# A change to a kernel

A Trainium2 kernel in raw Bass. Each change is traced through the code before it is run; then its result is given, and at the end why.

## The inputs

The reference program's inputs, by name, type and shape:

~~~text
x: float32 [3125, 16]
src: int32 [103125]
dst: int32 [103125]
edge_attr_13: float32 [103125, 13]
edge_type_8: int32 [103125]
L0_gnn_edge_emb: float32 [8, 256]
L0_gnn_w_ih: float32 [48, 16]
L0_gnn_w_hh: float32 [48, 16]
L0_gnn_b_ih: float32 [48]
L0_gnn_b_hh: float32 [48]
L1_gnn_fnet_w1: float32 [13, 32]
L1_gnn_fnet_b1: float32 [32]
L1_gnn_fnet_w2: float32 [32, 256]
L1_gnn_fnet_b2: float32 [256]
L1_gnn_gru_w_ih: float32 [48, 16]
L1_gnn_gru_w_hh: float32 [48, 16]
L1_gnn_gru_b_ih: float32 [48]
L1_gnn_gru_b_hh: float32 [48]
L2_gnn_W1: float32 [8, 16, 16]
L2_gnn_root1: float32 [16, 16]
L2_gnn_b1: float32 [16]
L2_gnn_W2: float32 [8, 16, 16]
L2_gnn_root2: float32 [16, 16]
L2_gnn_b2: float32 [16]
L3_gnn_W1: float32 [16, 64]
L3_gnn_b1: float32 [64]
L3_gnn_W2: float32 [64, 64]
L3_gnn_b2: float32 [64]
L3_gnn_W3: float32 [64, 16]
L3_gnn_b3: float32 [16]
~~~

## The kernel

This version passes the check below. Parts that the changes do not touch are left out, as marked.

~~~python
import concourse.bass as bass
from concourse import mybir
from contextlib import ExitStack
P = 128
N = 3125
E = 103125
F = 16
R = 8
A = 13
H1 = 32
H3 = 64
Q = 25
PN = N // Q
C = 24
NI = 17
J = 2 * NI * C
EP = P * J
ZROW = EP
G = 4
NG = C // G
MATVEC_GROUPS = 2
HI, LO = 98, 32
S = 9
PARTS = ((0, 9), (9, 8), (17, 8))
CX = 16
ROUND = 1.5 * 2 ** 23
KT = 102
T = 5
GRU = 4 * F
# ... lines 30 to 36 stand in the diff
    ACT = mybir.ActivationFunctionType
    X = mybir.AxisListType.X
    ctx = ExitStack()
    with ctx:
        def sb(name, shape, dt=f32):
            return ctx.enter_context(nc.sbuf_tensor(name, shape, dt))
        def sem(name):
            return ctx.enter_context(nc.semaphore(name))
        table16 = nc.dram_tensor("table16", (N, F), f32).ap()
        tableR = nc.dram_tensor("tableR", (N * R, F), f32).ap()
        table64 = nc.dram_tensor("table64", (N, H3), f32).ap()
        sums16 = nc.dram_tensor("sums16", (EP + 1, F), f32).ap()
        sums64 = nc.dram_tensor("sums64", (EP + 1, H3), f32).ap()
        counts = nc.dram_tensor("counts", (HI * LO,), f32).ap()
        keys = nc.dram_tensor("keys", (J, P), f16).ap()
# ... lines 52 to 56 left out
        typed = sb("typed", [P, J], i32)
        keeps = sb("keeps", [P, 2 * NI, F, 1 + C], bf16)
        norm = sb("norm", [P, J])
# ... lines 60 to 62 left out
        run2 = sb("run2", [P, 2, H3 * (1 + C)])
        flat2 = sb("flat2", [P, 2, C * H3])
# ... lines 65 to 74 left out
        hot_src = [hot_src2[:, h, :].bitcast(f8) for h in range(2)]
        pick = sb("pick", [P, CX, S])
        rmask = sb("rmask", [P, CX, R])
        attr2 = sb("attr2", [P, 2, C * P])
        hid = [attr2[0:3 * H1 + 1, h, 0:C * P // 2].bitcast(bf16) for h in range(2)]
# ... lines 80 to 86 stand in the diff
        ones = sb("ones", [P, P])
        hi_i = sb("hi_i", [P, HI], bf16)
        lo_i = sb("lo_i", [P, LO], bf16)
        pn_i = sb("pn_i", [P, PN])
        q_i = sb("q_i", [P, Q])
        part_i = sb("part_i", [P, 3])
        carry_p = sb("carry_p", [P, PN])
# ... lines 94 to 99 stand in the diff
        zero_b = sb("zero_b", [P, HI], bf16)
        dhi = sb("dhi", [P, J], bf16)
        dlo = sb("dlo", [P, J], bf16)
        def part(buf, n):
            return buf[:, :, :].rearrange("p a b -> p (a b)")[:, n * J:(n + 1) * J]
# ... lines 105 to 110 left out
        hot_hi = [hot[h][:, 0:C * HI].rearrange("p (c n) -> p c n", c=C) for h in range(2)]
        hot_lo = [hot[h][:, C * HI:C * (HI + LO)].rearrange("p (c n) -> p c n", c=C) for h in range(2)]
# ... lines 113 to 126 left out
        def by_slot(name, n, k=1):
            whole = sb(name, [P, k * Q * n])
# ... lines 129 to 146 stand in the diff
        wn23 = sb("wn23", [3 * H1 + 1, 3, F * F], bf16)
        wg1 = sb("wg1", [2 * F + 2, GRU])
        wr1 = sb("wr1", [F + 1, TAB + F])
        wr2 = sb("wr2", [F + 1, TAB + F])
        wc1 = sb("wc1", [F + 1, H3])
        wc2 = sb("wc2", [H3 + 1, H3])
        wc3 = sb("wc3", [H3, F])
# ... lines 154 to 165 stand in the diff
        keys_ps = ps[0:KT, 0:1024].rearrange("a (k e) -> a k e", e=P)
        def slots_ps(p, g):
# ... lines 168 to 174 stand in the diff
        s_const = sem("s_const")
# ... lines 176 to 182 stand in the diff
        s_endidx = sem("s_endidx")
        s_out_in, s_out = sem("s_out_in"), sem("s_out")
# ... lines 185 to 192 left out
        e_x3 = sem("e_x3")
        e_hot = [sem(f"e_hot{h}") for h in range(2)]
# ... lines 195 to 200 left out
        e_attr = [sem(f"e_attr{h}") for h in range(2)]
        e_hid_in = [sem(f"e_hid_in{h}") for h in range(2)]
        e_hid_ps = sem("e_hid_ps")
        e_hid = sem("e_hid")
# ... lines 205 to 209 left out
        k_b = [sem(f"k_b{h}") for h in range(2)]
        k_hot = sem("k_hot")
        k_stored = [sem(f"k_stored{h}") for h in range(2)]
        NB = 2 * NI
        class Pass:
            def __init__(self, table, index, sums, width, kind, gx, groups, before, typed_w=None):
                self.table, self.index, self.sums, self.width = table, index, sums, width
                self.kind, self.gx, self.ng, self.typed_w = kind, gx, groups, typed_w
# ... lines 218 to 238 stand in the diff
                     (tableR, typed, sums16, F, "norm", 3, 5, 2),
                     (table16, src, sums16, F, "plain", 4, 4, None),
                     (table64, src, sums64, H3, "plain", 4, 0, None),
                     (table16, src, sums16, F, "plain", 4, 4, None)):
            PASSES.append(Pass(*args[:7], PASSES[-1] if PASSES else None, args[7]))
        hist_in, hist_used = sem("hist_in"), sem("hist_used")
# ... lines 245 to 257 left out
        def steps(eng, count, body):
            body(0, True, False)
            with eng.Fori(1, count - 1) as t:
                body(t, False, False)
            body(count - 1, False, True)
# ... lines 263 to 266 left out
        def _(sp):
            sp.dma_start(x[:, :, :].rearrange("p q f -> p (q f)"),
                         x_in.rearrange("(p q) f -> p (q f)", q=Q)).then_inc(s_x, 16)
            sp.dma_start(wt[:, :], w_type).then_inc(s_x, 16)
            window = bass.AP(tensor=dst_in.tensor, offset=0, ap=[[J, P], [1, J + 2]])
# ... lines 272 to 290 stand in the diff
            def turn(first):
                if not first:
                    sp.sem_inc(s_turn["sp"], 1)
            def hot_load(p, b, h):
                sp.dma_start(hot_src2[:, h, 0:p.cx * 3 * P // 2],
                             hots[bass.ds(b, 1), :, (CX - p.cx) * 3 * P // 2:].rearrange("b p n -> p (b n)")).then_inc(e_hot[h], 16)
            def keys_load(b, h):
                at = keys.rearrange("j e -> (j e)")
                fro = at[bass.ds(b * (C * P) + (C - CX) * P, CX * P)].rearrange("(a n) -> a n", a=1)
                sp.dma_start(keys_b[h], fro.broadcast_to([P, CX * P])).then_inc(k_b[h], 16)
            def edge_pass(p):
                w = p.width
                sums = p.sums[0:EP, :].rearrange("(p j) f -> p (j f)", p=P)
# ... lines 304 to 321 stand in the diff
                        if p.kind == "matvec" and not final:
                            sp.wait_ge(e_w, t * (2 * NG) + (p.net_at + (h + 1) * NG))
# ... lines 324 to 337 stand in the diff
                                attr_load(t * 2 + (h + 2), h)
                            sp.wait_ge(e_hid3, t * 2 + (h + 1))
                            turn(first)
                            for k in range(4):
                                sp.dma_start(
                                    hiddens[bass.ds(t * 2 + h, 1), :, :, k, :].rearrange("b d i n -> (b i) d n"),
                                    hid3[h][k * H1:(k + 1) * H1, :, :]).then_inc(e_hid_stored[h], 16)
                        sp.wait_ge(e_flat, t * 2 + (p.blocks + h + 1))
                        sp.dma_start(sums[:, bass.ds((t * 2 + h) * (C * w), C * w)],
                                     flat[h][:, 0:C * w]).then_inc(e_stored[h], 16)
                steps(sp, NI, body)
                if p.number == 0:
                    for h in range(2):
                        sp.wait_ge(k_stored[h], 16 * NI)
                        sp.wait_ge(e_hid_stored[h], 64 * NI)
# ... lines 353 to 358 left out
            sp.dma_start(counts.rearrange("(a b) -> a b", b=LO), cnt[:, :]).then_inc(s_cnt, 16)
# ... lines 360 to 368 left out
            sp.wait_ge(s_zero, 32)
# ... lines 370 to 379 stand in the diff
                               pattern=[[1, P]], channel_multiplier=-1).then_inc(s_const, 1)
            pool.affine_select(out=above[:, :], in_=ones[:, :], compare_op=ALU.is_gt, fill=0.0, base=0,
                               pattern=[[-1, P]], channel_multiplier=1).then_inc(s_const, 1)
            pool.iota(hi_i[:, :], pattern=[[1, HI]], base=0, channel_multiplier=0,
                      allow_small_or_imprecise_dtypes=True).then_inc(s_const, 1)
            pool.iota(lo_i[:, :], pattern=[[1, LO]], base=0, channel_multiplier=0,
                      allow_small_or_imprecise_dtypes=True).then_inc(s_const, 1)
            pool.iota(pn_i[:, :], pattern=[[1, PN]], base=0, channel_multiplier=0,
                      allow_small_or_imprecise_dtypes=True).then_inc(s_const, 1)
            pool.iota(q_i[:, :], pattern=[[1, Q]], base=0, channel_multiplier=0,
                      allow_small_or_imprecise_dtypes=True).then_inc(s_const, 1)
            pool.iota(part_i[:, :], pattern=[[P, 3]], base=0, channel_multiplier=1,
                      allow_small_or_imprecise_dtypes=True).then_inc(s_const, 1)
            for p in PASSES:
                pool.wait_ge(s_tab, 16 * (p.number + 1))
                def body(t, first, final):
                    for h in range(2):
                        pool.wait_ge(e_slots, t * 2 + (p.blocks + h + 1))
                        if not first:
                            pool.sem_inc(s_turn["pool"], 1)
                        for c in range(p.cp):
                            pool.indirect_dma_start(
                                out=rows[h][:, c, 0:p.width], out_offset=None, in_=p.table[:, :],
                                in_offset=bass.IndirectOffsetOnAxis(ap=slot[h][:, c:c + 1], axis=0)
                            ).then_inc(e_got[h], 16)
# ... lines 405 to 408 left out
                for h in range(2):
                    pool.wait_ge(e_stored[h], 16 * (p.steps + NI))
# ... lines 411 to 416 left out
        def _(act):
# ... lines 418 to 422 left out
            def edge_pass(p):
                w = p.width
                def body(t, first, final):
                    for h in range(2):
                        if p.number == 0:
# ... lines 428 to 434 stand in the diff
                                n = p.type_at + h * p.ng + g
                                act.wait_ge(e_turned, t * (2 * p.ng) + (n + 1))
# ... lines 437 to 443 stand in the diff
                            act.wait_ge(e_stored[h], (t + p.steps) * 16)
                        nc.scalar.activation(
                            flat[h][:, 0:C * w].rearrange("p (j f) -> p f j", f=w),
                            run[h][:, 0:w, 1:1 + C], ACT.Copy).then_inc(e_flat, 1)
                steps(act, NI, body)
            def product(l):
                def body(g, first, final):
                    act.wait_ge(l_turned, g + (l.at + 1))
                    if not first:
                        act.wait_ge(l_made, g + l.at)
                    nc.scalar.activation(lt5[0:l.k, :, :], tr_ps[0:l.k, 0:T, 0:PN], ACT.Copy).then_inc(l_left, 1)
                steps(act, T, body)
            def root():
                activate(col[:, 1, :], col[:, 0, :], ACT.Sqrt)
            def gru(l):
# ... lines 459 to 469 stand in the diff
            root()
            edge_pass(PASSES[1])
            gru(L_gru[1])
            edge_pass(PASSES[2])
# ... lines 474 to 484 left out
            edge_pass(PASSES[6])
            product(L_gcn[1])
            product(L_gcn[2])
            edge_pass(PASSES[7])
# ... lines 489 to 495 stand in the diff
                    if not first:
                        pe.sem_inc(s_turn["pe"], 1)
                    for k in range(T):
                        i = nc.tensor.transpose(tr_ps[0:l.k, k, 0:PN], st5[:, k, 0:l.k], ident[0:PN, 0:PN])
                    i.then_inc(l_turned, 1)
                    pe.wait_ge(l_left, g + (l.at + 1))
                    if not first:
                        pe.sem_inc(s_turn["pe"], 1)
                        pe.wait_ge(l_copied, g + l.at)
                        pe.sem_inc(s_turn["pe"], 1)
                    for k in range(T):
                        i = nc.tensor.matmul(lin_ps[:, k, 0:l.n], lt5[0:l.k, k, :], l.w[:, :],
                                             start=True, stop=True)
                    i.then_inc(l_made, 1)
                steps(pe, T, body)
            def carries(p):
                pe.wait_ge(e_last, p.number + 1)
# ... lines 513 to 517 left out
                i.then_inc(e_carried, 1)
# ... lines 519 to 562 stand in the diff
                                                 start=(k == 0), stop=(k == 8), skip_group_check=True)
                            k += 1
# ... lines 565 to 570 stand in the diff
                    if h == 0:
                        picks(p, t, 1, g, first)
                    elif not final:
                        picks(p, t + 1, 0, g, first)
                def typed_part(t, h, g, first):
                    n = h * p.ng + g
                    pe.wait_ge(e_by_type, t * (2 * p.ng) + (p.type_at + n + 1))
                    turn(first)
                    if reused(t, p.type_at + n, 2):
                        pe.wait_ge(e_left, t * (2 * p.ng) + (p.type_at + n - 1))
# ... lines 581 to 587 stand in the diff
                    pe.wait_ge(e_left, t * (2 * p.ng) + (p.type_at + n + 1))
# ... lines 589 to 595 stand in the diff
                    n = p.net_at + h * NG + g
                    if g == 0:
                        pe.wait_ge(e_hid_in[h], (t + (p.attr_at + 1)) * 16)
                        turn(first)
# ... lines 600 to 602 left out
                    for c in range(G):
                        at = (g * G + c) * P
                        for d in range(3):
                            i = nc.tensor.matmul(edge_w[g % 2][:, c * F * F:(c + 1) * F * F], hid[h][:, at:at + P],
                                                 wn23[:, d, :], start=(d == 0), stop=(d == 2), skip_group_check=True)
# ... lines 608 to 613 stand in the diff
                                    next_picks(t, h, g // 2, first, final)
                                edge_matrices(t, h, g, first)
                        else:
                            for g in range(p.ng):
                                next_picks(t, h, g, first, final)
                                if p.is_typed:
                                    typed_part(t, h, g, first)
                                    if g:
                                        typed_product(t, h, g - 1, first)
# ... lines 623 to 628 stand in the diff
            for k in range(J // KT):
                i = nc.tensor.transpose(keys_ps[:, k, :], src_p[:, k * KT:(k + 1) * KT], ident[:, :])
            i.then_inc(k_out, 1)
            for n in range(2):
                pe.wait_ge(s_rows_in, n + 1)
                nc.tensor.matmul(misc_ps[:, 0:P], spread[:, :], ident[:, :], start=True,
                                 stop=True).then_inc(s_rows, 1)
            pe.wait_ge(s_rows_in, 3)
# ... lines 637 to 645 stand in the diff
            carries(PASSES[0])
            product(L_gru[0])
            for k in (1, 2):
                pick_pass(PASSES[k])
                carries(PASSES[k])
# ... lines 651 to 666 left out
        def _(dve):
# ... lines 668 to 684 left out
            def chained_steps(count, body):
                at = chain["n"]
# ... lines 687 to 701 left out
            def product(l, bias=True):
                def body(g, first, final):
                    if not first:
                        dve.wait_ge(l_turned, g + l.at)
                    V.tensor_scalar(st5[:, :, 0:l.k], state[:, bass.ds(g * T, T), 0:l.k], 1.0, None,
                                    ALU.mult).then_inc(l_staged, 1)
                    dve.wait_ge(l_made, g + (l.at + 1))
                    V.tensor_scalar(lin[:, bass.ds(g * T, T), 0:l.n], lin_ps[:, 0:T, 0:l.n], 1.0, None,
                                    ALU.mult).then_inc(l_copied, 1)
                steps(dve, T, body)
                dve.wait_ge(l_copied, l.at + T)
# ... lines 713 to 715 left out
            def masks(p, b):
                at = b * C + p.cp
# ... lines 718 to 726 left out
            def pick_mult(p, t, h, g, u):
                n = h * p.ng + g
                c0 = g * p.gx
                o = products(p, u)[:, 0:p.gx * S * F].rearrange("p (c q f) -> p c q f", c=p.gx, q=S)
                dve.wait_ge(e_picks, t * (2 * p.ng) + (p.pick_at + n + 1))
# ... lines 732 to 734 left out
            def pick_sum(p, t, h, g, u):
                n = h * p.ng + g
                c0 = p.cp + g * p.gx
                dve.wait_ge(e_picked, t * (2 * p.ng) + (p.pick_at + n + 1))
                sums_of[u] = mark(V.tensor_reduce(
                    rows[h][:, c0:c0 + p.gx, 0:F],
                    prods[u % 3][:, 0:p.gx * S * F].rearrange("p (c q f) -> p c f q", c=p.gx, q=S), X, ALU.add))
            def spread_types(p, t, h, g, u):
                n = h * p.ng + g
                c0 = g * p.gx
# ... lines 745 to 751 stand in the diff
            def pick_block(p, t, h):
                for g in range(p.ng):
# ... lines 754 to 759 left out
                if p.is_typed:
                    spread_types(p, t, h, p.ng - 2, p.ng - 2)
                    spread_types(p, t, h, p.ng - 1, p.ng - 1)
                    dve.wait_ge(e_by_type, t * (2 * p.ng) + (p.type_at + (h + 1) * p.ng))
# ... lines 764 to 775 left out
            def edge_pass(p, extra=None):
# ... lines 777 to 783 left out
                def body(t, first, final):
                    for h in range(2):
                        nt, nh = (t, 1) if h == 0 else (t + 1, 0)
                        more = p.ng and not (final and h == 1)
# ... lines 788 to 797 left out
                        if p.cp:
                            dve.wait_ge(e_got[h], t * (16 * p.cp) + (p.got_at + 16 * p.cp))
                        cols = C
# ... lines 801 to 811 stand in the diff
                        elif p.kind == "norm":
                            link(V.tensor_tensor(
                                m[:, 0:w, 1:1 + cols], rows[h][:, 0:cols, 0:w].rearrange("p j f -> p f j"),
                                norm[:, bass.ds((t * 2 + h) * C, cols)].unsqueeze(1).broadcast_to([P, w, cols]), ALU.mult))
# ... lines 816 to 847 left out
                V.tensor_tensor(msg2[:, 0, 0:Q * w].rearrange("p (q f) -> p q f", f=w),
                                run[1][:, 0:w, C].unsqueeze(1).broadcast_to([P, Q, w]),
                                carry_q[:, :].unsqueeze(2).broadcast_to([P, Q, w]), ALU.mult).then_inc(e_last, 1)
            def split(v):
                left = v
                for d in range(3):
                    link(V.tensor_copy(x3[:, d, :, :], left))
                    if d < 2:
                        link(V.tensor_tensor(x3r[:, :, :], left, x3[:, d, :, :], ALU.subtract))
                        left = x3r[:, :, :]
                dve.sem_inc(e_x3, 1)
# ... lines 859 to 863 left out
            def node_sums(p, o):
                w = p.width
                dve.wait_ge(e_ends, 16 * Q * (p.number + 1))
                dve.wait_ge(e_carried, p.number + 1)
# ... lines 868 to 871 left out
            def inverse_root():
                dve.sem_inc(s_act_in, 1)
# ... lines 874 to 888 left out
            def gru(l, h_in, h_out):
# ... lines 890 to 892 left out
                dve.sem_inc(s_act_in, 1)
# ... lines 894 to 901 left out
            dve.wait_ge(s_x, 32)
# ... lines 903 to 910 stand in the diff
            link(V.tensor_scalar(srcf, slot_of[:, :], float(PARTS[2][0]), None, ALU.is_ge))
            for behind, (q0, _), (q1, _) in ((src_t, *PARTS[0:2]), (srcf, *PARTS[1:3])):
                link(V.scalar_tensor_tensor(src_p, behind, float(P), src_p, ALU.mult, ALU.add))
                link(V.scalar_tensor_tensor(slot_of[:, :], behind, float(q0 - q1), slot_of[:, :], ALU.mult, ALU.add))
            dve.sem_inc(k_in, 1)
# ... lines 916 to 951 left out
            dve.sem_inc(s_rows_in, 1)
            dve.wait_ge(s_rows, 3)
            link(V.tensor_copy(carry2[:, :, :], misc_ps[:, 256:256 + 2 * R].rearrange("p (a r) -> p a r", a=2)))
            for r in range(R):
                link(V.tensor_scalar(fwd[:, :], mfirst[:, :], carry2[:, 0, r:r + 1], None, ALU.mult))
                link(V.scalar_tensor_tensor(fwd[:, :], mlast[:, :], carry2[:, 1, r:r + 1], fwd[:, :], ALU.mult, ALU.add))
                link(V.scalar_tensor_tensor(fwd[:, :], typ[:, :], float(r), fwd[:, :], ALU.is_equal, ALU.mult))
# ... lines 959 to 980 stand in the diff
                for d in range(3):
                    i = V.tensor_copy(hid3[h][:, d, :], relu)
                    if d < 2:
# ... lines 984 to 990 stand in the diff
            link(V.tensor_tensor_scan(cum[:, :], ones[0:PN, 0:Q], deg[:, :], 0.0, ALU.mult, ALU.add))
            dve.sem_inc(s_rows_in, 1)
# ... lines 993 to 1001 left out
            inverse_root()
# ... lines 1003 to 1009 stand in the diff
            link(V.tensor_tensor(wn2r[:, :], wn2r[:, :], wn23[:, 1, :], ALU.subtract))
            link(V.tensor_copy(wn23[:, 2, :], wn2r[:, :]))
            x_, y_, lin_ = x[:, :, :], y[:, :, :], lin[:, :, :]
# ... lines 1013 to 1017 left out
            dve.sem_inc(s_tab_in, 1)
            split(x_)
            for k, h_in in ((1, x_), (2, y_)):
# ... lines 1021 to 1024 left out
                if k == 1:
                    dve.sem_inc(s_tab_in, 1)
# ... lines 1027 to 1030 left out
            for k in range(2):
# ... lines 1032 to 1034 left out
                dve.sem_inc(s_tab_in, 1)
# ... lines 1036 to 1042 left out
            dve.sem_inc(s_act_in, 1)
            activated()
            link(V.tensor_reduce(col[:, 0, :], tmp2[:, :, 0:F], X, ALU.add))
            dve.sem_inc(s_act_in, 1)
# ... lines 1047 to 1051 left out
            dve.sem_inc(s_tab_in, 1)
# ... lines 1053 to 1060 left out
            dve.sem_inc(s_tab_in, 1)
# ... lines 1062 to 1069 left out
            dve.sem_inc(s_tab_in, 1)
# ... lines 1071 to 1077 left out
            dve.sem_inc(s_out_in, 1)
def kernel(**inputs):
# ... lines 1080 to 1100 left out
    def by_out(w):
        return w.reshape(-1, F, F).transpose(0, 2, 1).reshape(-1, F * F)
    attr = np.concatenate([a["edge_attr_13"], np.zeros((pad, A), np.float32)])
    arrays = {
        "x": a["x"],
# ... lines 1106 to 1112 stand in the diff
        "b_net1": np.concatenate([a["L1_gnn_fnet_b1"]] * 4).reshape(P, 1),
        "w_net2": by_out(np.concatenate([a["L1_gnn_fnet_w2"]] * 3 + [a["L1_gnn_fnet_b2"][None]])),
# ... lines 1115 to 1120 stand in the diff
        "w_gcn2": np.concatenate([a["L3_gnn_W2"], a["L3_gnn_b2"][None]]),
        "w_gcn3": a["L3_gnn_W3"],
        "b_gcn3": a["L3_gnn_b3"],
# ... lines 1124 to 1126 left out
    args = [nc.dram_tensor(k, v.shape, mybir.dt.from_np(v.dtype), kind="ExternalInput").ap() for k, v in arrays.items()]
# ... lines 1128 to 1130 left out
~~~

## The check

Each version is built for the chip and then run in the instruction-level simulator with its race detector on. The run must end, and the outputs must be finite and agree with the reference within bounds. A version can fail by a data race, a semaphore race, a deadlock, NaN or inf, wrong values, a read of memory that it has not written, or a refusal by the build. The simulator fills memory that was never written with NaN and refuses most reads of bytes that still belong to an earlier tile. The race detector takes semaphore waits and drains, with what follows from them, as order. Queue order serves between TensorE's matmuls and transposes, except in the row-tile case below; on another engine it does not order a compute instruction's write after an earlier compute instruction's read, whatever the distance. It also counts as data races, when nothing orders them, two engines on one PSUM bank and 32-partition quadrant, reads included; two matmuls from different row tiles of one tiling mode into one bank and quadrant; and two Pool instructions in which different Q7 cores both read or both write the same 16 partitions, the cores being counted from each operand's start partition. A wait on an engine's compute instruction covers its earlier compute instructions. Most reads of SBUF or PSUM bytes last written under another tensor's name are refused, padding included.

## Change 1, to the kernel above

~~~diff
--- before.py
+++ after.py
@@ -30,7 +30,7 @@
 TAB = R * F
 EPS = 1e-5
 def build(nc, x_in, src_in, dst_in, typ_in, attr_in, w_type, w_gru0, w_net1, b_net1, w_net2, w_gru1, w_rel1,
-          w_rel2, w_rel1s, w_rel2s, w_gcn1, w_gcn2, w_gcn3, b_gcn3, out):
+          w_rel2, w_type_s, w_rel1s, w_rel2s, w_gcn1, w_gcn2, w_gcn3, b_gcn3, out):
     f32, i32, bf16 = mybir.dt.float32, mybir.dt.int32, mybir.dt.bfloat16
     f16, f8 = mybir.dt.float16, mybir.dt.float8e4
     ALU = mybir.AluOpType
@@ -80,7 +80,7 @@
         prod = sb("prod", [P, G, F, F])
         prods = [prod[:, :, :, :].rearrange("p a b c -> p (a b c)")] + [
             msg2[:, h, F * (1 + C):F * (1 + C) + G * F * F] for h in range(2)]
-        relu = prod[:, 0:3, :, :].rearrange("p a b c -> p (a b c)")
+        relu = run2[:, 0, F * (1 + C):F * (1 + C) + C * P // 4]
         ident = sb("ident", [P, P])
         below = sb("below", [P, P])
         above = sb("above", [P, P])
@@ -94,6 +94,8 @@
         carry_q = sb("carry_q", [P, Q])
         by_type = attr2[:, 0, 0:CX * TAB].rearrange("p (c r f) -> p c r f", c=CX, r=R)
         by_type_t = [attr2[:, 1, 512 * k:512 * (k + 1)] for k in range(2)]
+        by_type0 = flat2[:, 0, C * F:C * F + 9 * TAB].rearrange("p (c r f) -> p c r f", c=9, r=R)
+        by_type0_t = [flat2[:, 1, C * F + 3 * P * k:C * F + 3 * P * (k + 1)] for k in range(2)]
         keys_b = [attr2[:, h, 2048:2048 + CX * P // 2].bitcast(f16) for h in range(2)]
         keys_t = sb("keys_t", [KT, J // KT, P], f16)
         spread = sb("spread", [P, P])
@@ -129,18 +131,18 @@
             return [whole[0:PN, i * Q * n:(i + 1) * Q * n].rearrange("p (q n) -> p q n", n=n) for i in range(k)], whole
         (ends,), ends_all = by_slot("ends", H3)
         (state,), state_all = by_slot("state", H3 + 1)
-        (lin,), lin_all = by_slot("lin", TAB + F)
+        (lin,), _ = by_slot("lin", TAB + F)
         (tmp, tmp2), tmp_all = by_slot("tmp", H3, 2)
-        attr = [whole[0:A, 0:C * P] for whole in (lin_all, tmp_all)]
+        attr = [tmp_all[0:4 * A, h * (C * P // 4):(h + 1) * (C * P // 4)] for h in range(2)]
         hid3 = [whole[:, 0:3 * C * P // 8].bitcast(bf16).rearrange("p (d n) -> p d n", d=3)
                 for whole in (ends_all, state_all)]
         col = sb("col", [PN, 3, Q])
         st5 = sb("st5", [PN, T, H3 + 1])
         lt5 = sb("lt5", [H3 + 1, T, PN])
         wt = sb("wt", [F, TAB])
-        ws = [None] + [sb(f"ws{k}", [TAB, F]) for k in (1, 2)]
+        ws = [sb(f"ws{k}", [TAB, F]) for k in range(3)]
         wg0 = sb("wg0", [2 * F + 2, GRU])
-        wn1 = sb("wn1", [A, H1])
+        wn1 = sb("wn1", [4 * A, P])
         bn1 = sb("bn1", [P, 1])
         wn2 = sb("wn2", [3 * H1 + 1, F * F])
         wn2r = sb("wn2r", [3 * H1 + 1, F * F])
@@ -154,12 +156,11 @@
         b3 = sb("b3", [PN, F])
         ps = ctx.enter_context(nc.psum_tensor("ps", [P, 8 * 512], f32))
         edge_w = [ps[:, 1024 * h:1024 * (h + 1)] for h in range(2)]
-        hid_ps = [ps[:, 1024 * h:1024 * (h + 1)].rearrange("p (a n) -> p a n", a=2)[:, :, 0:C * P // 8]
-                  for h in range(2)]
+        hid_ps = ps[:, 0:1024].rearrange("p (a n) -> p a n", a=2)[:, :, 0:C * P // 8]
         lin_ps = ps[0:PN, 0:1536].rearrange("p (t n) -> p t n", n=256)
         tr_ps = ps[:, 2048:3072].rearrange("p (t n) -> p t n", n=128)
         carry_ps = ps[0:PN, 0:4 * 512]
-        hist_ps = ps[0:HI, 3072:3072 + LO]
+        hist_ps = ps[0:HI, 3968:3968 + LO]
         misc_ps = ps[:, 3584:4096]
         turn_ps = [ps[:, 2048 + 512 * k:2560 + 512 * k] for k in range(2)]
         typed_ps = [ps[:, 3072 + 256 * k:3328 + 256 * k] for k in range(2)]
@@ -168,7 +169,10 @@
             if p.gx == 4:
                 at = 1024 * (g % p.buffers)
                 return ps[:, at:at + 1024].rearrange("p (c n) -> p c n", c=4)[:, :, 0:S * F]
-            bank = (0, 1, 2, 3, 7)[g % 5] if p.is_typed else 4 + g % 4
+            if p.number == 0:
+                bank = 2 + g % 2
+            else:
+                bank = (0, 1, 2, 3, 7)[g % 5] if p.is_typed else 4 + g % 4
             return ps[:, 512 * bank:512 * bank + 3 * S * F].rearrange("p (c n) -> p c n", c=3)
         s_edges, s_x, s_weights, s_attr_w, s_zero = (sem(n) for n in
             ("s_edges", "s_x", "s_weights", "s_attr_w", "s_zero"))
@@ -176,7 +180,7 @@
         s_dve = sem("s_dve")
         s_act = sem("s_act")
         s_act_in = sem("s_act_in")
-        s_turn = {n: sem(f"s_turn_{n}") for n in ("pool", "pe", "act", "sp")}
+        s_turn = {n: sem(f"s_turn_{n}") for n in ("pool", "pe", "act", "sp", "dve")}
         s_rows_in, s_rows = sem("s_rows_in"), sem("s_rows")
         s_hist, s_cnt_in, s_cnt, s_deg = sem("s_hist"), sem("s_cnt_in"), sem("s_cnt"), sem("s_deg")
         s_tab_in, s_tab = sem("s_tab_in"), sem("s_tab")
@@ -218,21 +222,22 @@
                 self.cx = gx * groups
                 self.cp = C - self.cx
                 self.is_typed = typed_w is not None and groups > 0
-                self.buffers = 5 if self.is_typed else 4
-                assert 2 * groups % self.buffers == 0
                 b = before
                 self.number = b.number + 1 if b else 0
+                self.buffers = 2 if self.number == 0 else 5 if self.is_typed else 4
+                assert 2 * groups % self.buffers == 0
+                self.by_type, self.by_type_t = (by_type, by_type_t) if self.number else (by_type0, by_type0_t)
                 self.blocks = self.number * NB
                 self.steps = self.number * NI
                 self.split_no = (b.split_no if b else 0) + (1 if groups else 0)
                 self.got_at = b.got_at + NI * b.cp * 16 if b else 0
-                self.hot_at = b.hot_at + (16 * NI if b.ng else 0) if b else 0
+                self.hot_at = b.hot_at + (16 * NI if b.ng and b.number else 0) if b else 0
                 self.pick_at = b.pick_at + NB * b.ng if b else 0
                 self.type_at = b.type_at + (NB * b.ng if b.is_typed else 0) if b else 0
                 self.net_at = b.net_at + (NB * NG if b.kind == "matvec" else 0) if b else 0
                 self.attr_at = b.attr_at + (NI if b.kind == "matvec" else 0) if b else 0
         PASSES = []
-        for args in ((tableR, typed, sums16, F, "plain", 4, 0, None),
+        for args in ((tableR, typed, sums16, F, "plain", 3, 3, 0),
                      (table16, src, sums16, F, "matvec", 3, MATVEC_GROUPS, None),
                      (table16, src, sums16, F, "matvec", 3, MATVEC_GROUPS, None),
                      (tableR, typed, sums16, F, "norm", 3, 5, 1),
@@ -272,19 +277,21 @@
             sp.dma_start(src[:, 0:J], src_in.rearrange("(p j) -> p j", p=P)).then_inc(s_edges, 16)
             sp.dma_start(typ[:, :], typ_in.rearrange("(p j) -> p j", p=P)).then_inc(s_edges, 16)
             sp.dma_start(dst[:, :], window).then_inc(s_edges, 16)
-            for to, fro in ((wg0, w_gru0), (wn1, w_net1), (bn1, b_net1), (wn2, w_net2), (wg1, w_gru1), (wr1, w_rel1),
-                            (wr2, w_rel2), (wc1, w_gcn1), (wc2, w_gcn2), (wc3, w_gcn3), (ws[1], w_rel1s), (ws[2], w_rel2s)):
+            for to, fro in ((wg0, w_gru0), (bn1, b_net1), (wn2, w_net2), (wg1, w_gru1), (wr1, w_rel1),
+                            (wr2, w_rel2), (wc1, w_gcn1), (wc2, w_gcn2), (wc3, w_gcn3), (ws[0], w_type_s), (ws[1], w_rel1s), (ws[2], w_rel2s)):
                 sp.dma_start(to[:, :], fro).then_inc(s_weights, 16)
             sp.dma_start(b3[:, :], b_gcn3.rearrange("(a f) -> a f", a=1).broadcast_to([PN, F])).then_inc(s_weights, 16)
-            sp.wait_ge(s_const, 1)
+            sp.wait_ge(s_const, 2)
+            for k in range(4):
+                sp.dma_start(wn1[k * A:(k + 1) * A, k * H1:(k + 1) * H1], w_net1).then_inc(s_weights, 16)
             sp.dma_start(sums16[EP:EP + 1, :], zero[0:1, 0:F]).then_inc(s_zero, 16)
             sp.dma_start(sums64[EP:EP + 1, :], zero[0:1, :]).then_inc(s_zero, 16)
             def store_table(n, to, fro):
                 sp.wait_ge(s_tab_in, n + 1)
                 sp.dma_start(to.rearrange("(p q a) f -> p q (a f)", p=PN, q=Q), fro).then_inc(s_tab, 16)
             def attr_load(b, h):
-                at = attr_in.rearrange("a j p -> a (j p)")
-                sp.dma_start(attr[h], at[:, bass.ds(b * (C * P), C * P)]).then_inc(e_attr[h], 16)
+                at = attr_in[bass.ds(b, 1), :, :].rearrange("b a n -> (b a) n")
+                sp.dma_start(attr[h], at).then_inc(e_attr[h], 16)
             def hid_load(b, h):
                 sp.dma_start(hid[h][0:3 * H1, :],
                              hiddens[bass.ds(b, 1), :, :, :, :].rearrange("b d i k n -> (b d i) (k n)")).then_inc(e_hid_in[h], 16)
@@ -304,18 +311,17 @@
                 if p.kind == "matvec":
                     hid_load(0, 0)
                     hid_load(1, 1)
-                if p.ng:
+                if p.ng and p.number:
                     hot_load(p, 0, 0)
                     hot_load(p, 1, 1)
                 if p.number == 0:
                     keys_load(0, 0)
-                    sp.wait_ge(s_tab, 16)
+                    keys_load(1, 1)
                     attr_load(0, 0)
                     attr_load(1, 1)
                 def body(t, first, final):
                     for h in range(2):
-                        more = not (final and h == 1)
-                        if p.ng and not final:
+                        if p.ng and p.number and not final:
                             sp.wait_ge(e_picks, t * (2 * p.ng) + (p.pick_at + (h + 1) * p.ng))
                             turn(first)
                             hot_load(p, t * 2 + (h + 2), h)
@@ -324,14 +330,13 @@
                             turn(first)
                             hid_load(t * 2 + (h + 2), h)
                         if p.number == 0:
-                            if more:
-                                if not (first and h == 0):
-                                    sp.wait_ge(k_hot, t * 2 + h)
-                                    turn(first)
-                                keys_load(t * 2 + (h + 1), 1 - h)
                             sp.wait_ge(k_hot, t * 2 + (h + 1))
                             sp.dma_start(hots[bass.ds(t * 2 + h, 1), :, :].rearrange("b p n -> p (b n)"),
                                          hot_src2[:, h, :]).then_inc(k_stored[h], 16)
+                            if not final:
+                                sp.wait_ge(k_hot, t * 2 + (h + 1))
+                                turn(first)
+                                keys_load(t * 2 + (h + 2), h)
                             if not final:
                                 sp.wait_ge(e_hid_ps, t * 2 + (h + 1))
                                 turn(first)
@@ -370,10 +375,11 @@
         @block.gpsimd
         def _(pool):
             pool.memset(zero[:, :], 0.0).then_inc(s_const, 1)
+            pool.memset(wn1[:, :], 0.0).then_inc(s_const, 1)
             pool.memset(ones[:, :], 1.0).then_inc(s_const, 1)
             pool.memset(ident[:, :], 0.0).then_inc(s_const, 1)
             pool.memset(zero_b[:, :], 0.0).then_inc(s_const, 1)
-            pool.wait_ge(s_const, 4)
+            pool.wait_ge(s_const, 5)
             pool.affine_select(out=ident[:, :], in_=ident[:, :], compare_op=ALU.not_equal, fill=1.0, base=0,
                                pattern=[[-1, P]], channel_multiplier=1).then_inc(s_const, 1)
             pool.affine_select(out=below[:, :], in_=ones[:, :], compare_op=ALU.is_gt, fill=0.0, base=0,
@@ -428,7 +434,7 @@
                             act.wait_ge(e_hid_ps, t * 2 + (h + 1))
                             if not (first and h == 0):
                                 act.wait_ge(e_hid3, t * 2 + h)
-                            nc.scalar.activation(relu.rearrange("p (a n) -> p a n", a=2), hid_ps[h], ACT.Relu,
+                            nc.scalar.activation(relu.rearrange("p (a n) -> p a n", a=2), hid_ps, ACT.Relu,
                                                  bias=bn1[:, 0:1]).then_inc(e_hid, 1)
                         if p.is_typed:
                             for g in range(p.ng):
@@ -437,7 +443,7 @@
                                 if reused(t, n, 2):
                                     act.wait_ge(e_typed, t * (2 * p.ng) + (n - 1))
                                 k = (h * p.ng + g) % 2
-                                nc.scalar.activation(by_type_t[k][:, 0:p.gx * P], turn_ps[k][:, 0:p.gx * P],
+                                nc.scalar.activation(p.by_type_t[k][:, 0:p.gx * P], turn_ps[k][:, 0:p.gx * P],
                                                      ACT.Copy).then_inc(e_left, 1)
                         act.wait_ge(e_scanned, t * 2 + (p.blocks + h + 1))
                         if not first:
@@ -459,11 +465,11 @@
                 product(l)
                 activate(tmp[:, :, 0:2 * F], lin[:, :, 0:2 * F], ACT.Sigmoid)
                 activate(y[:, :, :], tmp2[:, :, 0:F], ACT.Tanh)
-            act.wait_ge(s_const, 12)
+            act.wait_ge(s_const, 13)
             product(L_type)
             act.wait_ge(k_out, 1)
             nc.scalar.activation(keys_t[:, :, :], keys_ps, ACT.Copy).then_inc(k_left, 1)
-            act.wait_ge(s_weights, 208)
+            act.wait_ge(s_weights, 272)
             edge_pass(PASSES[0])
             root()
             gru(L_gru[0])
@@ -489,7 +495,7 @@
             root()
         @block.tensor
         def _(pe):
-            pe.wait_ge(s_const, 12)
+            pe.wait_ge(s_const, 13)
             def product(l):
                 def body(g, first, final):
                     pe.wait_ge(l_staged, g + (l.at + 1))
@@ -519,44 +525,38 @@
             def turn(first):
                 if not first:
                     pe.sem_inc(s_turn["pe"], 1)
-            def histogram_pass(p):
-                nc.tensor.matmul(hist_ps, zero_b[:, :], zero_b[:, 0:LO], start=True, stop=False)
-                def body(t, first, final):
-                    for h in range(2):
-                        pe.wait_ge(e_attr[h], t * 16 + 16)
-                        turn(first)
-                        if not first:
-                            pe.wait_ge(e_hid, t * 2 + (h - 1))
-                            turn(first)
-                        n = C * P // 8
-                        for k in range(4):
-                            for m in range(2):
-                                at = (2 * k + m) * n
-                                i = nc.tensor.matmul(hid_ps[h][k * H1:(k + 1) * H1, m, :], wn1[:, :],
-                                                     attr[h][:, at:at + n], start=True, stop=True)
-                        i.then_inc(e_hid_ps, 1)
-                        pe.wait_ge(hist_in, t * 2 + (h + 1))
-                        if not first:
-                            pe.sem_inc(s_turn["pe"], 1)
-                        for c in range(C):
-                            i = nc.tensor.matmul(hist_ps, hot_hi[h][:, c, :], hot_lo[h][:, c, :],
-                                                 start=False, stop=False)
-                        i.then_inc(hist_used, 1)
-                steps(pe, NI, body)
-                nc.tensor.matmul(hist_ps, zero_b[:, :], zero_b[:, 0:LO], start=False, stop=True).then_inc(s_hist, 1)
+            def first_products(t, h, first):
+                pe.wait_ge(e_attr[h], t * 16 + 16)
+                turn(first)
+                if not (first and h == 0):
+                    pe.wait_ge(e_hid, t * 2 + h)
+                    turn(first)
+                for m in range(2):
+                    i = nc.tensor.matmul(hid_ps[:, m, :], wn1[:, :],
+                                         attr[h][:, m * (C * P // 8):(m + 1) * (C * P // 8)], start=True, stop=True)
+                i.then_inc(e_hid_ps, 1)
+                pe.wait_ge(hist_in, t * 2 + (h + 1))
+                turn(first)
+                for c in range(C):
+                    i = nc.tensor.matmul(hist_ps, hot_hi[h][:, c, :], hot_lo[h][:, c, :], start=False, stop=False)
+                i.then_inc(hist_used, 1)
             def picks(p, t, h, g, first):
                 n = h * p.ng + g
                 if g == 0:
-                    pe.wait_ge(e_hot[h], t * 16 + (p.hot_at + 16))
+                    if p.number == 0:
+                        pe.wait_ge(k_hot, t * 2 + (h + 1))
+                    else:
+                        pe.wait_ge(e_hot[h], t * 16 + (p.hot_at + 16))
                     turn(first)
                 if reused(t, n, p.buffers):
                     pe.wait_ge(e_picked, t * (2 * p.ng) + (p.pick_at + n + 1 - p.buffers))
                     turn(first)
                 o = slots_ps(p, n)
+                skipped = 0 if p.number else CX - p.cx
                 for c in range(p.gx):
                     k = 0
                     for j, (q0, qn) in enumerate(PARTS):
-                        at = ((g * p.gx + c) * 3 + j) * P
+                        at = ((skipped + g * p.gx + c) * 3 + j) * P
                         for d in range(3):
                             i = nc.tensor.matmul(o[:, c, 0:qn * F], hot_src[h][0:PN, at:at + P],
                                                  x3[:, d, q0:q0 + qn, :].rearrange("p q f -> p (q f)"),
@@ -565,6 +565,9 @@
                 i.then_inc(e_picks, 1)
             def pick_pass(p):
                 pe.wait_ge(e_x3, p.split_no)
+                if p.number == 0:
+                    pe.wait_ge(k_hot, 1)
+                    nc.tensor.matmul(hist_ps, zero_b[:, :], zero_b[:, 0:LO], start=True, stop=False)
                 for g in range(p.ng):
                     picks(p, 0, 0, g, True)
                 def next_picks(t, h, g, first, final):
@@ -581,7 +584,7 @@
                         turn(first)
                     for c in range(p.gx):
                         i = nc.tensor.transpose(turn_ps[n % 2][:, c * P:(c + 1) * P],
-                                                by_type[:, g * p.gx + c, :, :].rearrange("p r f -> p (r f)"), ident[:, :])
+                                                p.by_type[:, g * p.gx + c, :, :].rearrange("p r f -> p (r f)"), ident[:, :])
                     i.then_inc(e_turned, 1)
                 def typed_product(t, h, g, first):
                     n = h * p.ng + g
@@ -589,7 +592,7 @@
                     turn(first)
                     for c in range(p.gx):
                         k = (g * p.gx + c) * F
-                        i = nc.tensor.matmul(typed_ps[h][:, k:k + F], by_type_t[n % 2][:, c * P:(c + 1) * P],
+                        i = nc.tensor.matmul(typed_ps[h][:, k:k + F], p.by_type_t[n % 2][:, c * P:(c + 1) * P],
                                              ws[p.typed_w][:, :], start=True, stop=True)
                     i.then_inc(e_typed, 1)
                 def edge_matrices(t, h, g, first):
@@ -608,6 +611,8 @@
                     i.then_inc(e_w, 1)
                 def body(t, first, final):
                     for h in range(2):
+                        if p.number == 0:
+                            first_products(t, h, first)
                         if p.kind == "matvec":
                             for g in range(NG):
                                 if g % 2 == 0 and g // 2 < p.ng:
@@ -623,6 +628,8 @@
                             if p.is_typed:
                                 typed_product(t, h, p.ng - 1, first)
                 steps(pe, NI, body)
+                if p.number == 0:
+                    nc.tensor.matmul(hist_ps, zero_b[:, :], zero_b[:, 0:LO], start=False, stop=True).then_inc(s_hist, 1)
             pe.wait_ge(s_x, 32)
             product(L_type)
             pe.wait_ge(k_in, 1)
@@ -637,9 +644,9 @@
             nc.tensor.matmul(misc_ps[:, 256:256 + R], tfwd[:, :], edges2[:, 0, :], start=True, stop=True)
             nc.tensor.matmul(misc_ps[:, 256 + R:256 + 2 * R], tbwd[:, :], edges2[:, 1, :],
                              start=True, stop=True).then_inc(s_rows, 1)
-            pe.wait_ge(s_weights, 208)
+            pe.wait_ge(s_weights, 272)
             pe.wait_ge(k_left, 1)
-            histogram_pass(PASSES[0])
+            pick_pass(PASSES[0])
             pe.wait_ge(s_rows_in, 4)
             nc.tensor.matmul(misc_ps[0:PN, 0:1], below[0:PN, 0:PN], cum[:, Q - 1:Q], start=True,
                              stop=True).then_inc(s_rows, 1)
@@ -745,7 +752,7 @@
                 if reused(t, n, p.ng):
                     dve.wait_ge(e_turned, t * (2 * p.ng) + (p.type_at + n + 1 - p.ng))
                 after(sums_of[u])
-                V.tensor_tensor(by_type[:, c0:c0 + p.gx, :, :],
+                V.tensor_tensor(p.by_type[:, c0:c0 + p.gx, :, :],
                                 rows[h][:, p.cp + c0:p.cp + c0 + p.gx, 0:F].unsqueeze(2).broadcast_to([P, p.gx, R, F]),
                                 rmask[:, c0:c0 + p.gx, :].unsqueeze(3).broadcast_to([P, p.gx, R, F]),
                                 ALU.mult).then_inc(e_by_type, 1)
@@ -801,11 +808,14 @@
                         if p.is_typed:
                             cols = p.cp
                             dve.wait_ge(e_typed, t * (2 * p.ng) + (p.type_at + (h + 1) * p.ng))
-                            V.tensor_tensor(
-                                m[:, 0:F, 1 + p.cp:1 + C],
-                                typed_ps[h][:, 0:p.cx * F].rearrange("p (j f) -> p f j", f=F),
-                                norm[:, bass.ds((t * 2 + h) * C + p.cp, p.cx)].unsqueeze(1).broadcast_to([P, F, p.cx]),
-                                ALU.mult)
+                            messages = typed_ps[h][:, 0:p.cx * F].rearrange("p (j f) -> p f j", f=F)
+                            if p.kind == "plain":
+                                V.tensor_copy(m[:, 0:F, 1 + p.cp:1 + C], messages)
+                            else:
+                                V.tensor_tensor(
+                                    m[:, 0:F, 1 + p.cp:1 + C], messages,
+                                    norm[:, bass.ds((t * 2 + h) * C + p.cp, p.cx)].unsqueeze(1).broadcast_to([P, F, p.cx]),
+                                    ALU.mult)
                         if p.kind == "plain":
                             link(V.tensor_copy(m[:, 0:w, 1:1 + cols],
                                                rows[h][:, 0:cols, 0:w].rearrange("p j f -> p f j")))
@@ -903,8 +913,9 @@
             link(V.tensor_copy(state[:, :, 0:F], x[:, :, :]))
             product(L_type)
             dve.sem_inc(s_tab_in, 1)
+            split(x[:, :, :])
             dve.wait_ge(s_edges, 48)
-            dve.wait_ge(s_const, 12)
+            dve.wait_ge(s_const, 13)
             link(V.tensor_copy(srcf, src[:, :]))
             div_mod(srcf, src_p, slot_of[:, :])
             V.tensor_scalar(src_t, slot_of[:, :], float(PARTS[1][0]), None, ALU.is_ge)
@@ -959,22 +970,29 @@
                 link(V.tensor_tensor(norm[:, :], norm[:, :], fwd[:, :], ALU.add))
             link(V.tensor_scalar(norm[:, :], norm[:, :], 1.0, None, ALU.max))
             link(V.reciprocal(norm[:, :], norm[:, :]))
-            def hot_rows(t, h, first, final):
+            def hot_sources(t, h, first):
+                if not first:
+                    dve.wait_ge(k_stored[h], t * 16)
+                dve.wait_ge(k_b[h], t * 16 + 16)
+                dve.sem_inc(s_turn["dve"], 1)
+                for j in range(3):
+                    i = V.tensor_scalar(hot_src[h].rearrange("p (c j e) -> p c j e", c=CX, j=3)[:, :, j, :],
+                                        keys_b[h].rearrange("p (c e) -> p c e", e=P), part_i[:, j:j + 1], None,
+                                        ALU.is_equal, saturate=False)
+                i.then_inc(k_hot, 1)
+            def extra(t, h, first, final):
+                if h == 0:
+                    hot_sources(t, 1, first)
+                elif not final:
+                    hot_sources(t + 1, 0, False)
                 if not first:
                     dve.wait_ge(hist_used, t * 2 + (h - 1))
-                    dve.wait_ge(k_stored[h], t * 16)
-                dve.wait_ge(k_b[h], t * 16 + 16)
                 V.tensor_tensor(hot_hi[h][:, :, :],
                                 dhi[:, bass.ds((t * 2 + h) * C, C)].unsqueeze(2).broadcast_to([P, C, HI]),
                                 hi_i[:, :].unsqueeze(1).broadcast_to([P, C, HI]), ALU.is_equal)
                 V.tensor_tensor(hot_lo[h][:, :, :],
                                 dlo[:, bass.ds((t * 2 + h) * C, C)].unsqueeze(2).broadcast_to([P, C, LO]),
                                 lo_i[:, :].unsqueeze(1).broadcast_to([P, C, LO]), ALU.is_equal).then_inc(hist_in, 1)
-                for j in range(3):
-                    i = V.tensor_scalar(hot_src[h].rearrange("p (c j e) -> p c j e", c=CX, j=3)[:, :, j, :],
-                                        keys_b[h].rearrange("p (c e) -> p c e", e=P), part_i[:, j:j + 1], None,
-                                        ALU.is_equal, saturate=False)
-                i.then_inc(k_hot, 1)
                 if not first:
                     dve.wait_ge(e_hid_stored[h], t * 64)
                 dve.wait_ge(e_hid, t * 2 + (h + 1))
@@ -984,7 +1002,8 @@
                         link(i)
                         link(V.tensor_tensor(relu, relu, hid3[h][:, d, :], ALU.subtract))
                 i.then_inc(e_hid3, 1)
-            edge_pass(PASSES[0], extra=hot_rows)
+            hot_sources(0, 0, True)
+            edge_pass(PASSES[0], extra)
             dve.wait_ge(s_hist, 1)
             V.tensor_copy(cnt[:, :], hist_ps).then_inc(s_cnt_in, 1)
             dve.wait_ge(s_deg, 16)
@@ -1003,7 +1022,7 @@
             link(V.tensor_tensor(dinv[:, :], col[:, 1, :], have[:, :], ALU.mult))
             for h in range(2):
                 V.memset(hid[h][3 * H1:, :], 1.0)
-            dve.wait_ge(s_weights, 208)
+            dve.wait_ge(s_weights, 272)
             link(V.tensor_copy(wn23[:, 0, :], wn2[:, :]))
             link(V.tensor_tensor(wn2r[:, :], wn2[:, :], wn23[:, 0, :], ALU.subtract))
             link(V.tensor_copy(wn23[:, 1, :], wn2r[:, :]))
@@ -1106,7 +1125,7 @@
         "src": np.concatenate([a["src"], np.zeros(pad, np.int32)]),
         "dst": np.concatenate([np.full(1, -1, np.int32), a["dst"], np.full(pad, N, np.int32), np.full(1, N + 1, np.int32)]),
         "typ": np.concatenate([a["edge_type_8"], np.zeros(pad, np.int32)]),
-        "attr": attr.reshape(P, J, A).transpose(2, 1, 0),
+        "attr": attr.reshape(P, 2 * NI, 4, C // 4, A).transpose(1, 2, 4, 3, 0).reshape(2 * NI, 4 * A, C * P // 4),
         "w_type": a["L0_gnn_edge_emb"].reshape(R, F, F).transpose(2, 0, 1).reshape(F, TAB),
         "w_gru0": gru_weights(a["L0_gnn_w_ih"], a["L0_gnn_w_hh"], a["L0_gnn_b_ih"], a["L0_gnn_b_hh"]),
         "w_net1": a["L1_gnn_fnet_w1"],
@@ -1115,6 +1134,7 @@
         "w_gru1": gru_weights(a["L1_gnn_gru_w_ih"], a["L1_gnn_gru_w_hh"], a["L1_gnn_gru_b_ih"], a["L1_gnn_gru_b_hh"]),
         "w_rel1": rel_weights(a["L2_gnn_W1"], a["L2_gnn_root1"], a["L2_gnn_b1"]),
         "w_rel2": rel_weights(a["L2_gnn_W2"], a["L2_gnn_root2"], a["L2_gnn_b2"]),
+        "w_type_s": a["L0_gnn_edge_emb"].reshape(R, F, F).transpose(0, 2, 1).reshape(TAB, F),
         "w_rel1s": a["L2_gnn_W1"].reshape(TAB, F),
         "w_rel2s": a["L2_gnn_W2"].reshape(TAB, F),
         "w_gcn1": np.concatenate([a["L3_gnn_W1"], a["L3_gnn_b1"][None]]),
~~~

### Trace

1. Inventory, in diff order.
- Signature: `w_type_s` added.
- `relu` moves to run2[:,0,400:1168].
- `by_type0` and `by_type0_t` are placed in flat2.
- `attr` moves to tmp_all, [52,768] per h. ws[0] is new and wn1 becomes [52,128].
- PSUM: one `hid_ps` (banks 0,1), `hist_ps` at 3968 (bank 7), pass 0 slots in banks 2,3.
- `s_turn["dve"]` added.
- Pass fields: `buffers`, `by_type`, `hot_at`. Pass 0 becomes gx 3, 3 groups, typed_w 0.
- SP: weights, wn1 blocks, attr and keys loads.
- Pool: wn1 memset. s_const 12→13, s_weights 208→272.
- ACT: operands. PE: `first_products`, `picks`, `pick_pass`.
- DVE: typed copy, early `split`, `hot_sources`/`extra`.
- Host: attr layout and w_type_s.

2. Constants. The load list holds wg0, bn1, wn2, wg1, wr1, wr2, wc1, wc2, wc3, ws0, ws1, ws2 = 12. With b3 it is 13, with four wn1 blocks 17, and 17·16 = 272. s_const: 5 memsets, 3 selects, 5 iotas = 13. The counts agree.

3. wn1. Is the memset ordered before the DMA blocks? SP does `wait_ge(s_const, 2)`, and wn1 is the second Pool instruction to increment. A wait on it covers the first too. PE waits for 13 and 272. The blocks sit at rows 13k, columns 32k, and the zeros outside them come from the memset.

4. attr values. Host shape is (34, 4·13, 768): row k·13+a, column c·128+p with c in 0..5. The old code put quarter k of the 3072 columns into hidden rows 32k. The block-diagonal wn1 [52,128] times [52,384] gives the same. The output is 384 fp32, under one bank. The layout holds.

5. Placement. flat uses 0:384; by_type0 is 384 to 384+9·128 = 1536, the exact width. The transposed halves are 384:768 and 768:1152 of flat2[:,1]. run uses 400 and relu ends at 1168 of 1600. tmp_all needs 1536 of 3200. Products need 3·144 = 432. All fit; SBUF growth is under 500 bytes per partition.

6. The removed `sp.wait_ge(s_tab, 16)` guarded attr[0] in lin against the table store. attr no longer touches lin, and attr[1] lived in tmp_all before. Could relu overwrite a setup scratch? ACT writes it after e_hid_ps 1, which PE reaches only after `k_hot` 1, incremented after the DVE setup. That closes it. Whether x3 shares bytes with setup scratch is in left-out lines.

7. Bank 7. `hist_ps` shares it with misc_ps. Can the zero matmul meet DVE reading carry2 from misc_ps? `pe.wait_ge(k_hot, 1)` precedes it, and hot_sources(0,0) follows that read in DVE order. At the end DVE copies hist_ps, then waits for s_deg, and the fourth s_rows_in follows. The misc_ps matmul waits for that increment. Typed products use bank 6, transposes 4 and 5, slots 2 and 3.

8. hid_ps single buffering. Block n = 2t+h. PE waits e_hid ≥ n, ACT waits e_hid_ps ≥ n+1 and e_hid3 ≥ n. n=0 skips both reuse waits; n=1 waits for 1; n=33 waits for 33. This also protects the single relu.

9. Slots with 2 buffers and 3 groups. The local index is h·3+g, and six per step is even. picks(0,0,2) waits for e_picked 1, supplied by the DVE's first pick block. In body n, the third next pick waits for the first mult of block n+1. DVE must do that before waiting for e_typed of block n. The placement of pick_block and of `extra` in lines 777 to 797 is left out. With `extra`, then next pick block, then the e_typed wait, the chain runs: PE hist n, picks (n+1,0), typed (n,0), picks (n+1,1), typed (n,1), picks (n+1,2), typed (n,2). The spreads of n+1 wait for turned groups of n, which follow in time. No cycle appears from the printed lines.

10. hot_src. Does hot_sources(n+1) overwrite blocks PE still reads for n-1? DVE already waited for e_picks of n-1 in its mults, and k_stored[h] ≥ 16t covers the store. First trip: hot_sources(0,0), then (0,1) without waits. At t=0,h=1, (1,0) waits for 16. The last is (16,1). Keys: two initial loads and 32 more make 34; each reload waits for k_hot n+1. PE's k_hot ≥ n+1 matches.

11. Offset. keys_b covers edges 8 to 23 of a block; the last 9 begin at 15, hot index 7 = CX−cx. `skipped = 0 if p.number else CX - p.cx` gives 7 in pass 0. Later passes load already offset. hot_at excludes pass 0, which does no hot_load.

12. Bank 6 between typed_ps[0] and [1]. Does PE write block n+1 while DVE reads n? typed_product(n+1) waits e_left, and ACT copies for n+1 come after its wait on e_scanned for n, which follows the DVE read. Closed.

13. Typed values. w_type puts emb[r,out,in] at (in,r,out); w_type_s is transpose(0,2,1), rows (r,in), column out. The same product results. The unlinked `V.tensor_copy` into m is followed by a linked one, whose wait covers it. The two write disjoint columns.

14. split counts. Pass 0 has split_no 1, pass 1 has 2; DVE calls split(x) early and split(x_) later. The second overwrites x3 after all pass 0 e_picks were waited for. type_at becomes 102, even, so the parity of the two turn buffers holds.

15. ACT against carries. carry_ps covers banks 0 to 3; PE waits e_last, and DVE waited for the last e_hid and mults before it.

16. Weighing. No certain fault was found. The riskiest new access is hot_src written by DVE and read by PE in the same pass, closed by `pe.wait_ge(k_hot, t * 2 + (h + 1))` and the e_picks waits. The remaining risk is a deadlock if the left-out order of `extra` and the next pick block differs, or hidden aliases of x3. The forecast is a pass.

Verdict before the run: it passes the check (chance of passing: 73 in 100).

### Result

The version passed the check.

## Why change 1 passed

A near version failed with a data race:

~~~text
PsumBankConflict: PSUM bank conflict (core 0): DVE READ(ps) and the earlier PE WRITE(ps) both use PSUM bank 7, partitions 0-31, and nothing orders them: the earlier instruction is PE instruction #63 and engine DVE is only synchronized with PE instructions through #62.
Prior Instruction I-4412 :  PE Matmult wait:S[e_x3]>=1 out=[dt.float32@ps_set+3968:[[4096, 98], [1, 32]]] in=[dt.bfloat16@zero_b_set:[[98, 128], [1, 32]], dt.bfloat16@zero_b_set:[[98, 128], [1, 98]]] start_tensor_calc=True stop_tensor_calc=False tile_size=(128, 128) tile_position=(0, 0) 
[cut]
~~~

From that version to this one:

~~~diff
--- before.py
+++ after.py
@@ -567,4 +567,5 @@
                 pe.wait_ge(e_x3, p.split_no)
                 if p.number == 0:
+                    pe.wait_ge(k_hot, 1)
                     nc.tensor.matmul(hist_ps, zero_b[:, :], zero_b[:, 0:LO], start=True, stop=False)
                 for g in range(p.ng):
~~~

The easiest break is in PSUM bank 7. The change moves `hist_ps` to column 3968, and 3968 // 512 = 7, the bank of `misc_ps` (3584:4096). The kernel before had it at 3072, bank 6, so its opening zero matmul could not meet a `misc_ps` read. The change also adds `split(x[:, :, :])` soon after `product(L_type)`, so `e_x3` reaches 1 long before DVE reads `carry2`.

Inside `pick_pass`, the near version gated the zero matmul only by `pe.wait_ge(e_x3, p.split_no)`. Its message shows that matmul at ps+3968 with `wait:S[e_x3]>=1`, PE #63, against a DVE read of bank 7 synchronized only through #62. The read is likely `V.tensor_copy(carry2[:, :, :], misc_ps[:, 256:256 + 2 * R]...)`, which waits on `s_rows` 3; the message does not name it.

Here `pe.wait_ge(k_hot, 1)` stands before the matmul. The first `k_hot` increment is in `hot_sources(0, 0, True)`, which DVE issues after the `carry2` copy. By the check's rule, a wait on an engine's compute instruction covers its earlier compute instructions, and two engines on one bank and quadrant need an order. The Trainium skill's PSUM page also calls such an overlap a hardware error. At the end, DVE copies `hist_ps` before its fourth `s_rows_in` increment, which PE awaits before using `misc_ps` again.

The trace in hindsight. Step 7 decided it: it asks whether the zero matmul can meet the `carry2` read in bank 7 and closes it with `pe.wait_ge(k_hot, 1)`, the very line that the near version lacks. Step 10 is false in "(0,1) without waits": with `first` true only the `k_stored` wait is skipped, and `dve.wait_ge(k_b[h], t * 16 + 16)` still waits for 16. The keys load closes through that wait. Step 9 rested on left-out lines for the order of `extra`, the next pick block and the `e_typed` wait; the pass settles that no deadlock arose in the simulated run. The doubt in steps 6 and 16 about x3 sharing bytes with setup scratch is settled as far as the check sees. No chip run was made.

To carry over. When a PSUM accumulator moves into a bank and quadrant that another engine still reads, and the waits before its first matmul can pass before that read, check that this matmul is ordered after the reader's last read there, for instance by a wait on that read or on a later compute instruction of the reader.
